# A change to a kernel

A Trainium2 kernel in raw Bass. Each change is traced through the code before it is run; then its result is given, and at the end why.

## The inputs

The reference program's inputs, by name, type and shape:

~~~text
x: float32 [50000, 128]
src: int32 [25000]
dst: int32 [25000]
edge_attr_9: float32 [25000, 9]
edge_type_16: int32 [25000]
edge_type_8: int32 [25000]
L0_gnn_weight: float32 [8, 128, 128]
L0_gnn_root: float32 [128, 128]
L0_gnn_bias: float32 [128]
L1_gnn_self_weight: float32 [128, 128]
L1_gnn_bases: float32 [2, 128, 128]
L1_gnn_base_weights: float32 [16, 2]
L2_gnn_w0: float32 [32, 1, 32]
L2_gnn_w1: float32 [32, 1, 32]
L2_gnn_w2: float32 [32, 1, 32]
L2_gnn_w3: float32 [32, 1, 32]
L2_gnn_w4: float32 [32, 1, 32]
L3_gnn_W_msg: float32 [128, 128]
L3_gnn_b_msg: float32 [128]
L3_gnn_W_att: float32 [256, 1]
L3_gnn_b_att: float32 [1]
L3_gnn_W_ih: float32 [384, 128]
L3_gnn_b_ih: float32 [384]
L3_gnn_W_hh: float32 [384, 128]
L3_gnn_b_hh: float32 [384]
L3_gnn_gamma: float32 [128]
L3_gnn_beta: float32 [128]
~~~

## The kernel

This version passes the check below. Parts that the changes do not touch are left out, as marked.

~~~python
import math
from contextlib import ExitStack
import numpy as np
import concourse.bass as bass
from concourse import mybir
from concourse.alu_op_type import AluOpType as ALU
F32 = mybir.dt.float32
I32 = mybir.dt.int32
ACT = mybir.ActivationFunctionType
AX_X = mybir.AxisListType.X
P = 128
N_NODES, D = 50000, 128
N_EDGES = 25000
J = 4
GROUP = J * P
GROUPS = -(-N_NODES // GROUP)
ROWS = GROUPS * GROUP
ITERS = -(-N_EDGES // GROUP)
TILES = ITERS * J
EDGES = TILES * P
# ... lines 21 to 25 left out
R0, R1, R2 = 8, 2, 9
N_TYPE16 = 16
PB = 512
# ... lines 29 to 74 left out
                out[p, 4 + j, 1:] = w121[i, j, :] * n1
    return out
NODE_TILES = ROWS // P
NT = 2 * J
LAST = ITERS - 1
# ... lines 80 to 85 stand in the diff
    full = spherical_constants()
    out = np.zeros((P, 7), np.float32)
    for p in range(P):
        if p < 32:
            assert all(abs(full[p, 1 + j, 1 + k]) < 1e-9 for j in range(3) for k in range(3) if j != k)
# ... lines 91 to 101 left out
class Step:
    def __init__(self, value, par, half):
        self.value, self.par, self.half = value, par, half
    def plus(self, n):
        return Step(self.value + n, (self.par + n) % 2, self.half + (self.par + n) // 2)
    def at_least(self, n):
        return not isinstance(self.value, int) or self.value >= n
def number(n):
    return Step(n, n % 2, n // 2)
def build(nc, x, src, dst, dst_next, dst_flat, type8_flat, attr, type16, type8, w_rel, root, bias, self_w, bases, base_w,
          w0, w1, w2, w3, w4, w_msg, b_msg, w_att, b_att, w_ihT, b_ih, w_hhT, b_hh, gamma, beta,
          sph, sph_cols, out):
    with ExitStack() as ctx:
# ... lines 115 to 117 left out
        def sems(*names):
            new = [nc.alloc_semaphore(name=n) for n in names]
            phase_sems.extend(new)
            return new
# ... lines 122 to 127 left out
        newT = table("newT", D, ROWS)
        passed = ctx.enter_context(nc.semaphore("passed"))
        def wait_apart(eng, sem, value):
            eng.wait_ge(sem, value)
            eng.sem_inc(passed, 1)
        def first(it):
            return isinstance(it, int) and it == 0
        ident = sb("ident", P, P)
# ... lines 136 to 140 left out
        wide = sb("wide", P, EDGES)
        dst_row = wide[:].bitcast(I32)
        dump_f = sb("dump_f", P, 1)
        repeat = sb("repeat", P, TILES)
        coef = sb("coef", P, TILES * R2)
        w_all = sb("w_all", P, R2 * P)
        b_row = sb("b_row", P, D)
        gx_flat, gd_flat = sb("gx", P, 2 * J * W), sb("gd", P, 2 * J * W)
        gx, gd = (t[:, 0:2 * J * D].rearrange("p (a j d) -> p a j d", a=2, j=J) for t in (gx_flat, gd_flat))
        hs = sb("hs", P, 2, J, D)
        hd = sb("hd", P, J, D)
        hT = sb("hT", P, GROUP)
        aT = sb("aT", P, GROUP)
        prod = sb("prod", P, 2, R2 * D)
        msg = sb("msg", P, J, D)
        comb = sb("comb", P, J, D)
        stats = sb("stats", P, 2 * J, 6)
        mv = sb("mv", P, 2 * J, 2)
        rstd, shift = sb("rstd", P, 2 * J), sb("shift", P, 2 * J)
# ... lines 160 to 245 stand in the diff
                    dve.bn_aggr(mv[:, 0, :], coef[:, 0:GROUPS * 6]).then_inc(v_s, 1)
                    dve.wait_ge(v_s, 1)
                    dve.tensor_scalar(std[:, 0:1], mv[:, 0, 1:2], EPS, None, ALU.add).then_inc(v_s, 1)
                    dve.wait_ge(sd_s, 1)
                    dve.reciprocal(rstd[:, 0:1], std[:, 0:1]).then_inc(v_s, 1)
                    dve.wait_ge(v_s, 3)
                    dve.tensor_tensor(gb[:, 2:3], rstd[:, 0:1], gb[:, 0:1], ALU.mult).then_inc(v_s, 1)
                    dve.wait_ge(v_s, 4)
                    dve.scalar_tensor_tensor(out=shift[:, 0:1], in0=mv[:, 0, 0:1], scalar=-1.0,
# ... lines 255 to 271 stand in the diff
            @block.sync
            def _(sp):
                sp.dma_start(src_i[:], src).then_inc(ld, 16)
                sp.dma_start(dst_i[:], dst).then_inc(ld, 16)
                sp.dma_start(b_row[:], bias.broadcast_to([P, D])).then_inc(ld, 16)
                sp.wait_ge(ld, 48)
            @block.gpsimd
            def _(pool):
                pool.memset(ident[:], 0.0).then_inc(const, 1)
                pool.wait_ge(const, 1)
                pool.affine_select(out=ident[:], in_=ident[:], compare_op=ALU.not_equal, fill=1.0,
                                   base=0, pattern=[[-1, P]], channel_multiplier=1).then_inc(const, 1)
            @block.vector
            def _(dve):
                dve.wait_ge(ld, 48)
                dve.tensor_copy(dst_f[:], dst_i[:]).then_inc(conv, 1)
                dve.wait_ge(conv, 1)
# ... lines 289 to 295 left out
        ld, const, step, picked, pe_done = sems("plan_ld", "plan_const", "plan_step", "plan_pick", "plan_pe")
        with nc.Block() as block:
# ... lines 298 to 316 left out
            def _(sp):
                ends_dram = dst_flat.rearrange("a (c p q) -> p c (a q)", c=2, p=HALF)[:, :, P - 1:P]
                with nc.allow_non_contiguous_dma(reason="one word for each edge tile"):
                    sp.dma_start(ends_i, ends_dram.rearrange("p c q -> p (c q)")).then_inc(ld, 16)
                sp.dma_start(next_i, dst_next).then_inc(ld, 16)
                sp.dma_start(by_edge_i, dst_flat.rearrange("a (c p q) -> p c (a q)", c=2, p=HALF)).then_inc(ld, 16)
                sp.wait_ge(ld, 48)
# ... lines 324 to 376 left out
            def _(pe):
# ... lines 378 to 381 left out
                for c in range(2):
                    mm = pe.matmul(psum[:, 1, c * HALF:(c + 1) * HALF], ones[0:HALF, :], diag[c],
# ... lines 384 to 388 left out
                for w in range(2):
                    for c in range(2):
                        mm = pe.matmul(psum[:, 3 + w, 0:NODE_TILES], by_edge[:, c * P:(c + 1) * P],
# ... lines 392 to 394 left out
        def sorted_program(own):
# ... lines 396 to 399 left out
            x1, x2, x3 = table("x1_w", ROWS, W), table("x2_w", ROWS, W), table("x3_w", ROWS, W)
            nx, nh = own_sb("nx", P, 2, NT, W), own_sb("nh", P, NT, D)
            gxw, gdw = (t[:].rearrange("p (a j d) -> p a j d", a=2, j=J) for t in (gx_flat, gd_flat))
            xb = gd[:].rearrange("p a j d -> p (a j) d")
            nhT = own_sb("nhT", P, 2, GROUP)
            res = own_sb("res", P, 2, NT, W)
            newT_now = res[:].rearrange("p a j d -> p a (j d)")[:, :, 0:NT * P]
            sel = own_sb("sel", P, 2, 2 * J, P)
            masked = own_sb("masked", P, R0, GROUP)
# ... lines 409 to 411 left out
            for q in "eno":
                st_of[q], mv_of[q] = own_sb(q + "_st", P, 2, NT, 6), own_sb(q + "_mv", P, 2, NT, 2)
                sd_of[q] = own_sb(q + "_sd", P, 2, NT)
                if q == "o":
                    rs_of[q], sh_of[q] = res[:, :, :, D], res[:, :, :, D + 1]
                else:
                    rs_of[q], sh_of[q] = own_sb(q + "_rs", P, 2, NT), own_sb(q + "_sh", P, 2, NT)
# ... lines 419 to 425 stand in the diff
                key = wide[:, 512:512 + TILES]
# ... lines 427 to 436 stand in the diff
                    sp.wait_ge(step, 4)
                    for c in range(2):
                        at = P + c * HALF * P
                        sp.dma_start(key_pad[:, at:at + HALF * P].rearrange("a (p q) -> p (a q)", q=P),
                                     flipped[:, c * P:(c + 1) * P]).then_inc(st, 16)
                    sp.wait_ge(st, 64)
                    def load(it, a):
                        sp.dma_start(rows[a], key_pad[:, bass.ds(it * GROUP, 6 * P)]
                                     .broadcast_to([P, 6 * P])).then_inc((k0, k1)[a], 16)
                    load(0, 0)
                    load(1, 1)
                    with sp.Fori(1, ITERS // 2) as m:
                        for a in range(2):
                            sp.wait_ge(dn, m * 2 + (a - 1))
# ... lines 451 to 456 stand in the diff
                    for c in range(2):
                        mm = pe.transpose(psum[0:HALF, 0, c * P:(c + 1) * P], key[:, c * HALF:(c + 1) * HALF],
                                          ident[:])
                    mm.then_inc(tr_s, 1)
                @block.vector
                def _(dve):
                    dve.memset(none, -1.0).then_inc(step, 1)
                    dve.wait_ge(ld, 16)
                    dve.tensor_copy(invcnt[:], kind_i).then_inc(step, 1)
                    dve.wait_ge(step, 2)
                    dve.scalar_tensor_tensor(out=key, in0=dst_f[:], scalar=float(R0), in1=invcnt[:],
                                             op0=ALU.mult, op1=ALU.add).then_inc(step, 1)
                    dve.wait_ge(tr_s, 1)
                    dve.tensor_copy(flipped, psum[0:HALF, 0, 0:2 * P]).then_inc(step, 1)
# ... lines 471 to 477 stand in the diff
                        dve.tensor_reduce(invcnt[:, bass.ds(it * J, J)], equal, AX_X, ALU.add).then_inc(dn, 1)
                        dve.wait_ge(dn, it + 1)
                    with dve.Fori(0, ITERS // 2) as m:
                        for a in range(2):
                            body(m * 2 + a, m, a)
                    body(ITERS - 1, ITERS // 2, 0)
# ... lines 484 to 496 left out
            def has(i, ahead):
                return not isinstance(i.value, int) or i.value + ahead <= LAST
# ... lines 499 to 514 left out
            def sums(pe, i, c, windows, bank, node_w):
                for j in range(J):
# ... lines 517 to 519 left out
                    for w in range(2):
                        mm = pe.matmul(o, sel[:, c, 2 * j + w, :],
                                       messages[:, bass.ds(windows[c * J + j] * D + w * D, D)],
                                       start=node_w is None and w == 0, stop=w == 1)
                return mm
            def fused(name, kind, x_in, x_out, weights, node_weight=None):
                dense = kind == 0 or kind == 1
                names = ["w", "ga0", "ga1", "nl0", "nl1", "st0", "st1", "kl0", "kl1", "index",
                         "e_stat", "e_mv", "e_var", "e_std", "e_rs", "e_sh",
# ... lines 529 to 535 stand in the diff
                n_w = len(weights) + (node_weight is not None)
                xin_w = D if kind == 0 else W
                gx_, nx_ = gxw[:, :, :, 0:xin_w], nx[:, :, :, 0:xin_w]
                row_tile = lambda tab, i: tab[bass.ds(i.value * (NT * P), NT * P), :].rearrange(
                    "(j p) d -> p j d", p=P)
                def stats_half(dve, which, n, q, tiles):
                    a = q.par
                    for k in range(n):
                        dve.bn_stats(st_of[which][:, a, k, :], tiles(k)).then_inc(s[which + "_stat"], 1)
# ... lines 545 to 551 left out
                def root_half(act, which, n, q):
                    act.wait_ge(s[which + "_var"], q.value + 1)
                    act.activation(sd_of[which][:, q.par, 0:n], sd_of[which][:, q.par, 0:n],
                                   ACT.Sqrt).then_inc(s[which + "_std"], 1)
                def scale_half(dve, which, n, q):
# ... lines 557 to 586 left out
                def sp_program(sp):
# ... lines 588 to 605 left out
                    def body(i):
                        if has(i, 3):
                            load_kinds(i.plus(3))
                        if has(i, 2):
                            load_nodes(i.plus(2))
                        sp.wait_ge(s["o_sh"], i.value + 1)
                        sp.dma_start(row_tile(x_out, i), res[:, i.par]).then_inc(st[i.par], 16)
                    steps(body)(sp)
                    sp.wait_ge(st[0], 16 * (LAST // 2 + 1))
                    sp.wait_ge(st[1], 16 * ((LAST + 1) // 2))
                def act_program(act):
                    def edge_relu(e):
# ... lines 618 to 621 left out
                            act.wait_ge(ga[a], e.half * 16 * J + 16 * J)
                        if e.at_least(2):
                            act.wait_ge(s["etr"], e.value - 1)
                        for k in range(J):
                            rs, sh = ((e_rs[:, a, k:k + 1], e_sh[:, a, k:k + 1]) if kind == 0 else
# ... lines 627 to 634 stand in the diff
                            if kind == 0:
                                act.activation(messages[:, bass.ds(t * D, D)], psum[:, 1, k * D:(k + 1) * D],
                                               ACT.Copy, scale=invcnt[:, bass.ds(t, 1)]).then_inc(s["msg"], 1)
                            elif kind == 1:
                                if k == 0 and e.at_least(1):
                                    act.wait_ge(s["msg"], e.value * J)
                                act.activation(prod[:, 0, k * D:(k + 1) * D],
                                               psum[:, 1, k * D:(k + 1) * D],
                                               ACT.Copy, scale=coef[:, bass.ds(t * R1, 1)]).then_inc(s["part"], 1)
                            else:
                                act.wait_ge(s["emm"], t + 1)
                                if k >= 2 or e.at_least(1):
                                    act.wait_ge(s["msg"], t - 1)
                                act.activation(product(k % 2)[:, :, 4], psum[:, (1, 4)[k % 2], 0:D], ACT.Copy,
                                               scale=coef[:, bass.ds(t * R2, 1)]).then_inc(s["part"], 1)
                    def node_relu(i):
# ... lines 651 to 656 left out
                        for k in range(NT):
                            rs, sh = ((n_rs[:, i.par, k:k + 1], n_sh[:, i.par, k:k + 1]) if kind == 0 else
                                      (nx_[:, i.par, k, D:D + 1], nx_[:, i.par, k, D + 1:D + 2]))
                            act.activation(nh[:, k, :], nx_[:, i.par, k, 0:D], ACT.Relu, bias=sh,
                                           scale=rs).then_inc(s["nh"], 1)
                    def node_evacuate(i, c):
                        act.wait_ge(s["ntr"], i.value * 2 + (c + 1))
                        if i.at_least(1):
                            act.wait_ge(s["ndone"], i.value * 2 + (c - 1))
                        act.activation(nhT[:, c, :], psum[:, 3 + c, :], ACT.Copy).then_inc(s["nev"], 1)
                    def next_relus(i):
                        if kind == 0:
                            if has(i, 3):
                                root_half(act, "e", J, i.plus(3))
                            if has(i, 1):
                                root_half(act, "n", NT, i.plus(1))
                        if has(i, 3):
# ... lines 674 to 695 stand in the diff
                def product(half):
# ... lines 697 to 702 stand in the diff
                        if kind == 0:
                            dve.wait_ge(kl[e.par], e.half * 16 + 16)
                            for r in range(R0):
                                dve.scalar_tensor_tensor(out=masked[:, r, :], in0=kinds[:, e.par, :],
                                                         scalar=float(r), in1=psum[:, 0, :], op0=ALU.is_equal,
                                                         op1=ALU.mult).then_inc(s["emask"], 1)
                        else:
                            dve.tensor_copy(hT[:], psum[:, 0, :]).then_inc(s["eev"], 1)
                    def edge_messages(e):
# ... lines 712 to 740 left out
                            dve.tensor_reduce(out, z, AX_X, ALU.add).then_inc(s["msg"], 1)
                    def residual(i, c):
# ... lines 743 to 751 left out
                        dve.tensor_tensor(res[:, i.par, c * J:(c + 1) * J, 0:D],
                                          psum[:, 5 + c, :].rearrange("p (j d) -> p j d", j=J),
                                          base, ALU.add).then_inc(s["res"], 1)
                    def next_stats(i):
# ... lines 756 to 759 left out
                        if has(i, 1):
                            q = i.plus(1)
                            dve.wait_ge(nl[q.par], q.half * 16 + 16)
                            stats_half(dve, "n", NT, q, lambda k: nx_[:, q.par, k, :])
                    def next_scales(i):
                        if has(i, 3):
                            scale_half(dve, "e", J, i.plus(3))
                        if has(i, 1):
                            scale_half(dve, "n", NT, i.plus(1))
# ... lines 769 to 776 stand in the diff
                            stats_half(dve, "e", J, e, lambda k: gx_[:, e.par, k, :])
                            scale_half(dve, "e", J, e)
                        bring_hT(e)
                        if kind != 0:
                            edge_messages(e)
# ... lines 782 to 807 stand in the diff
                    def edge_transpose(e):
                        if e.at_least(1):
# ... lines 810 to 834 stand in the diff
                            else:
                                if k >= 2 or e.at_least(1):
                                    pe.wait_ge(s["msg"], e.value * J + (k - 1))
                                pe.matmul(psum[:, (1, 4)[k % 2], 0:D], h, w_all[:, 0:D], start=True, stop=True)
                                mm = pe.matmul(psum[:, 2 + k % 2, C_W1:C_END], h, w_all[:, C_W1:C_END],
                                               start=True, stop=True)
                            mm.then_inc(s["emm"], 1)
                    def node_transpose(i, c):
                        if i.at_least(1):
                            pe.wait_ge(s["nev"], i.value * 2 + (c - 1))
                        for k in range(J):
                            pe.wait_ge(s["nh"], i.value * NT + (c * J + k + 1))
                            mm = pe.transpose(psum[:, 3 + c, k * P:(k + 1) * P], nh[:, c * J + k, :], ident[:])
                        mm.then_inc(s["ntr"], 1)
                    def node_sums(i, c, windows):
                        ready(pe, s["msg"], s["sel"], i, c)
                        if dense:
                            pe.wait_ge(s["nev"], i.value * 2 + (c + 1))
# ... lines 853 to 878 stand in the diff
                    block.gpsimd(pool_program)
                    block.scalar(act_program)
                    block.vector(dve_program)
                    block.tensor(pe_program)
                end_phase()
            def gated_layer(x_in):
                names = ["w", "bias", "sums", "ga0", "ga1", "nl0", "nl1", "st0", "st1", "index", "eh", "etr", "eev", "emm",
                         "dot", "att", "sig", "part", "msg", "sel", "nh", "ntr", "nev", "agg", "base", "atr",
                         "aT", "gate", "t1", "t2", "n", "d", "dz", "new", "res"]
                s = dict(zip(names, sems(*[f"s3_{n}" for n in names])))
                ga, nl, st = ([s[f"{q}{a}"] for a in range(2)] for q in ("ga", "nl", "st"))
# ... lines 890 to 897 left out
                BANK_R, BANK_Z, BANK_NH, BANK_NI = (2, 4), (3, 5), 6, 7
# ... lines 899 to 915 left out
                    def body(i):
                        if has(i, 4):
                            gather(i.plus(4))
# ... lines 919 to 929 left out
                    def body(i):
                        if has(i, 2):
                            load_nodes(i.plus(2))
                        sp.wait_ge(s["new"], i.value * 2 + 2)
                        sp.dma_start(newT[:, bass.ds(i.value * (NT * P), NT * P)],
                                     newT_now[:, i.par]).then_inc(st[i.par], 16)
# ... lines 936 to 954 left out
                    def edge_messages(e):
                        act.wait_ge(s["part"], e.value + 1)
                        act.wait_ge(s["sig"], e.value + 1)
                        for k in range(J):
                            act.activation(messages[:, bass.ds((e.value * J + k) * D, D)],
                                           prod[:, 0, k * D:(k + 1) * D], ACT.Copy,
                                           scale=att_s[:, e.par, 2, k:k + 1]).then_inc(s["msg"], 1)
# ... lines 962 to 1043 left out
                    def bring_hT(e):
                        dve.wait_ge(s["etr"], e.value + 1)
                        if e.at_least(1):
                            dve.wait_ge(s["emm"], e.value)
                        dve.tensor_copy(hT[:], psum[:, 0, :]).then_inc(s["eev"], 1)
# ... lines 1049 to 1088 left out
                    dve.tensor_tensor(bvec[:, 6:8], bvec[:, 0:2], bvec[:, 3:5], ALU.add).then_inc(s["bias"], 1)
# ... lines 1090 to 1118 left out
                def pe_program(pe):
                    def edge_transpose(e):
                        for k in range(J):
                            pe.wait_ge(s["eh"], e.value * 2 * J + (k + 1))
                            mm = pe.transpose(psum[:, 0, k * P:(k + 1) * P], hs[:, e.par, k, :], ident[:])
                        mm.then_inc(s["etr"], 1)
                    def edge_products(e):
                        pe.wait_ge(s["eev"], e.value + 1)
                        for k in range(J):
                            mm = pe.matmul(psum[:, 1, k * D:(k + 1) * D], hT[:, k * P:(k + 1) * P],
                                           w_all[:, 0:D], start=True, stop=True)
                        mm.then_inc(s["emm"], 1)
                    def half(i, c, windows):
# ... lines 1132 to 1134 left out
                        for k in range(J):
                            pe.wait_ge(s["nh"], i.value * NT + (c * J + k + 1))
                            mm = pe.transpose(psum[:, BANK_Z[c], k * P:(k + 1) * P], nh[:, c * J + k, :], ident[:])
# ... lines 1138 to 1150 left out
                        for k in range(J):
                            mm = pe.transpose(psum[:, 0, k * P:(k + 1) * P], summed[:, k * P:(k + 1) * P], ident[:])
# ... lines 1153 to 1168 left out
                    def body(i):
                        windows = load_windows(i, mybir.EngineType.PE)
                        half(i, 0, windows)
                        half(i, 1, windows)
                        if has(i, 3):
                            edge_transpose(i.plus(3))
                    steps(body)(pe)
                with nc.Block() as block:
                    block.sync(sp_program)
                    block.gpsimd(pool_program)
                    block.scalar(act_program)
                    block.vector(dve_program)
                    block.tensor(pe_program)
# ... lines 1182 to 1188 stand in the diff
            pairs = spherical_pairs()
            with nc.Block() as block:
                spread = prod[:, 0, 0:5 * 32].rearrange("p (k w) -> p k w", k=5)
                sph_s = prod[:, 1, 0:R2 * 4].rearrange("p (m c) -> p m c", m=R2)
                cols_s = prod[:, 1, 64:71]
                at3 = coef[:].rearrange("p (t m) -> p t m", m=R2)
                mix3 = mix[:].rearrange("p (t c) -> p t c", c=9)
                @block.sync
                def _(sp):
                    sp.dma_start(prod[:, 1, 0:R2 * 4], sph.rearrange("p m c -> p (m c)")).then_inc(ld, 16)
                    sp.dma_start(cols_s, sph_cols).then_inc(ld, 16)
                    sp.dma_start(coef[:], attr).then_inc(ld, 16)
# ... lines 1201 to 1239 left out
        def general(own):
            before = sb("before", P, P, keep=own)
            onehot = sb("onehot", P, TILES, R0, keep=own)
            same = sb("same", P, J, P, keep=own)
            x1, x2, x3 = table("x1", ROWS, D), table("x2", ROWS, D), table("x3", ROWS, D)
            agg, counts = table("agg", ROWS, D), table("counts", ROWS, R0)
            ld, const, step, rep = sems("gen_ld", "gen_const", "gen_step", "gen_rep")
            with nc.Block() as block:
                @block.sync
                def _(sp):
                    sp.dma_start(dst_row[:], dst_flat.broadcast_to([P, EDGES])).then_inc(ld, 16)
                    sp.dma_start(coef[:, 0:TILES].bitcast(I32), type8).then_inc(ld, 16)
                    sp.dma_start(w_all[:, 0:R0 * P].rearrange("p (r o) -> p r o", r=R0),
                                 w_rel.rearrange("r i o -> i r o")).then_inc(ld, 16)
                    sp.wait_ge(ld, 48)
                @block.gpsimd
                def _(pool):
                    pool.memset(before[:], 1.0).then_inc(const, 1)
                    pool.iota(dump_f[:], [[0, 1]], base=DUMP, channel_multiplier=1,
                              allow_small_or_imprecise_dtypes=True).then_inc(const, 1)
                    pool.wait_ge(const, 2)
                    pool.affine_select(out=before[:], in_=before[:], compare_op=ALU.is_gt, fill=0.0,
                                       base=0, pattern=[[-1, P]], channel_multiplier=1).then_inc(const, 1)
# ... lines 1263 to 1294 left out
                def _(dve):
                    dve.memset(gx[:], 0.0).then_inc(zs, 1)
# ... lines 1297 to 1328 left out
                def _(pe):
                    with pe.Fori(0, ITERS) as it:
                        for k in range(J):
                            pe.wait_ge(eq_s, it * J + (k + 1))
                            pe.matmul(psum[:, 0, k * R0:(k + 1) * R0], same[:, k, :],
                                      onehot[:, bass.ds(it * J + k, 1), :].rearrange("p a r -> p (a r)"),
                                      start=True, stop=True).then_inc(pe_s, 1)
# ... lines 1336 to 1369 left out
                    def body(it, pair, a):
                        dve.wait_ge((cg0, cg1)[a], pair * (16 * J) + 16 * J)
                        dve.tensor_copy(cnt[:, bass.ds(it * (J * R0), J * R0)].rearrange("p (j r) -> p j r", j=J),
                                        gx[:, a, :, 0:R0]).then_inc(cc, 1)
# ... lines 1374 to 1669 left out
                def _(sp):
                    sp.dma_start(w_all[:, 0:D], w_msg).then_inc(ld3, 16)
                    sp.dma_start(w_all[:, D:2 * D], b_msg.broadcast_to([P, D])).then_inc(ld3, 16)
                    sp.dma_start(w_all[:, 2 * D:4 * D], w_att.broadcast_to([P, 2 * D])).then_inc(ld3, 16)
                    sp.dma_start(w_all[:, 4 * D:4 * D + 1], b_att.broadcast_to([P, 1])).then_inc(ld3, 16)
                    sp.wait_ge(ld3, 64)
# ... lines 1676 to 1830 left out
~~~

## The check

Each version is built for the chip and then run in the instruction-level simulator with its race detector on. The run must end, and the outputs must be finite and agree with the reference within bounds. A version can fail by a data race, a semaphore race, a deadlock, NaN or inf, wrong values, a read of memory that it has not written, or a refusal by the build. The simulator fills memory that was never written with NaN and refuses most reads of bytes that still belong to an earlier tile.

## Change 1, to the kernel above

~~~diff
--- before.py
+++ after.py
@@ -80,6 +80,8 @@
 assert NODE_TILES == NT * ITERS and TILES % 2 == 0
 HALF = TILES // 2
 BAD_MAX = 1 << 23
+SLOTS = 7
+assert ITERS % SLOTS == 0 and 2 * SLOTS * NT * P <= EDGES
 W = D + 2
 C_W1, C_W3, C_W4, C_END = 128, 160, 256, 352
 def spherical_columns():
@@ -160,86 +162,93 @@
         std = sb("std", P, 2 * J)
         att = sb("att", P, 3, J)
         psum = ctx.enter_context(nc.psum_tensor("psum", [P, 8, PB], F32))
+        def pick_coefficients(eng, done, kind, types, picked):
+            acc = coef[:, 0:TILES * R1].rearrange("p (t b) -> p t b", b=R1)
+            eng.memset(coef[:, 0:TILES * R1], 0.0).then_inc(done, 1)
+            eng.wait_ge(done, 1)
+            n = 1
+            for r in range(N_TYPE16):
+                for b in range(R1):
+                    w = types[:, r * R1 + b:r * R1 + b + 1]
+                    eng.tensor_scalar(picked[:, :, b], kind, float(r), w, ALU.is_equal, ALU.mult).then_inc(done, 1)
+                n += R1
+                eng.wait_ge(done, n)
+                for b in range(R1):
+                    eng.tensor_tensor(acc[:, :, b], acc[:, :, b], picked[:, :, b], ALU.add).then_inc(done, 1)
+                n += R1
+                eng.wait_ge(done, n)
         def basis_coefficients(name, picked):
             ld1, c1 = sems(name + "_ld", name + "_step")
             with nc.Block() as block:
-                kind, acc = repeat[:].bitcast(I32), coef[:, 0:TILES * R1].rearrange("p (t b) -> p t b", b=R1)
-                bw = prod[:, 0, 0:N_TYPE16 * R1]
+                kind, types = repeat[:].bitcast(I32), prod[:, 0, 0:N_TYPE16 * R1]
                 @block.sync
                 def _(sp):
                     sp.dma_start(kind, type16).then_inc(ld1, 16)
-                    sp.dma_start(bw, base_w.broadcast_to([P, N_TYPE16 * R1])).then_inc(ld1, 16)
+                    sp.dma_start(types, base_w.broadcast_to([P, N_TYPE16 * R1])).then_inc(ld1, 16)
                     sp.dma_start(w_all[:, 0:R1 * D].rearrange("p (b o) -> p b o", b=R1),
                                  bases.rearrange("b i o -> i b o")).then_inc(ld1, 16)
                     sp.wait_ge(ld1, 48)
                 @block.vector
                 def _(dve):
                     dve.wait_ge(ld1, 48)
-                    dve.memset(coef[:, 0:TILES * R1], 0.0).then_inc(c1, 1)
-                    dve.wait_ge(c1, 1)
-                    n = 1
-                    for r in range(N_TYPE16):
-                        for b in range(R1):
-                            w = bw[:, r * R1 + b:r * R1 + b + 1]
-                            dve.tensor_scalar(picked[:, :, b], kind, float(r), w, ALU.is_equal,
-                                              ALU.mult).then_inc(c1, 1)
-                        n += R1
-                        dve.wait_ge(c1, n)
-                        for b in range(R1):
-                            dve.tensor_tensor(acc[:, :, b], acc[:, :, b], picked[:, :, b], ALU.add).then_inc(c1, 1)
-                        n += R1
-                        dve.wait_ge(c1, n)
+                    pick_coefficients(dve, c1, kind, types, picked)
             end_phase()
         gate_w = sb("gate_w", P, 6 * D)
         wi, wh = gate_w[:, 0:3 * D], gate_w[:, 3 * D:6 * D]
         bvec = att[:].rearrange("p a b -> p (a b)")
         bn_st = coef[:, 0:GROUPS * 6].rearrange("p (g c) -> p g c", c=6)
         def last_phase(name, x3):
-            (f_ld, v_s, sd_s, ld0, ld1_, st0, st1, y_s, tr_s, res_s) = sems(
-                *[f"{name}_{n}" for n in ("ld", "v", "sd", "ld0", "ld1", "st0", "st1", "y", "tr", "res")])
-            loaded, stored = (ld0, ld1_), (st0, st1)
+            (f_ld, v_s, sd_s, y_s, tr_s, res_s, *dma) = sems(
+                *[f"{name}_{n}" for n in ("ld", "v", "sd", "y", "tr", "res")],
+                *[f"{name}_{n}{a}" for n in ("ld", "st") for a in range(SLOTS)])
+            loaded, stored = dma[:SLOTS], dma[SLOTS:]
             gb = att[:].rearrange("p a b -> p (a b)")
+            step_w = NT * P
+            slot = [wide[:, 2 * a * step_w:2 * (a + 1) * step_w] for a in range(SLOTS)]
+            rows = [t[:, 0:step_w] for t in slot]
+            updT = [t[:, step_w:2 * step_w] for t in slot]
+            row_tile = lambda tab, g: tab[bass.ds(g * step_w, step_w), 0:D].rearrange(
+                "(j p) d -> p j d", p=P)
+            banks = lambda a: psum[:, 2 * (a % 3):2 * (a % 3) + 2, :]
+            def laps(engine, body):
+                for a in range(SLOTS):
+                    body(a, a, 0)
+                with engine.Fori(1, ITERS // SLOTS) as lap:
+                    for a in range(SLOTS):
+                        body(lap * SLOTS + a, a, lap)
             with nc.Block() as block:
                 @block.sync
                 def _(sp):
                     sp.dma_start(gb[:, 0:1], gamma).then_inc(f_ld, 16)
                     sp.dma_start(gb[:, 1:2], beta).then_inc(f_ld, 16)
-                    sp.sem_inc(res_s, 2)
-                    with sp.Fori(0, GROUPS // 2) as it:
-                        for a in range(2):
-                            g = it * 2 + a
-                            sp.wait_ge(res_s, g + 1)
-                            sp.dma_start(gx[:, a], x3[bass.ds(g * GROUP, GROUP), 0:D]
-                                         .rearrange("(j p) d -> p j d", p=P)).then_inc(loaded[a], 16)
-                            sp.dma_start(gd[:, a].rearrange("p j d -> p (j d)"),
-                                         newT[:, bass.ds(g * GROUP, GROUP)]).then_inc(loaded[a], 16)
+                    def load(g, a, lap):
+                        if not first(lap):
+                            sp.wait_ge(stored[a], lap * 16)
+                        sp.dma_start(updT[a], newT[:, bass.ds(g * step_w, step_w)]).then_inc(loaded[a], 16)
+                        sp.dma_start(rows[a].rearrange("p (j d) -> p j d", d=D), row_tile(x3, g)
+                                     ).then_inc(loaded[a], 16)
+                    laps(sp, load)
                 @block.scalar
                 def _(act):
                     act.wait_ge(v_s, 2)
                     act.activation(std[:, 0:1], std[:, 0:1], ACT.Sqrt).then_inc(sd_s, 1)
                     act.wait_ge(v_s, 5)
-                    with act.Fori(0, GROUPS // 2) as it:
-                        for a in range(2):
-                            g = it * 2 + a
-                            act.wait_ge(loaded[a], it * 32 + 32)
-                            act.activation(hs[:, a].rearrange("p j d -> p (j d)"),
-                                           gd[:, a].rearrange("p j d -> p (j d)"), ACT.Identity,
-                                           bias=gb[:, 3:4], scale=gb[:, 2:3]).then_inc(y_s, 1)
-                            act.wait_ge(res_s, g + 3)
-                            act.dma_start(out[bass.ds(g * GROUP, GROUP), :].rearrange("(j p) d -> p j d", p=P),
-                                          comb[:] if a else msg[:]).then_inc(stored[a], 16)
-                    for q in stored:
-                        act.wait_ge(q, 16 * (GROUPS // 2))
+                    def scaled(g, a, lap):
+                        act.wait_ge(loaded[a], lap * 32 + 32)
+                        act.activation(updT[a], updT[a], ACT.Identity, bias=gb[:, 3:4], scale=gb[:, 2:3]
+                                       ).then_inc(y_s, 1)
+                    laps(act, scaled)
                 @block.tensor
                 def _(pe):
-                    with pe.Fori(0, GROUPS // 2) as it:
-                        for a in range(2):
-                            g = it * 2 + a
-                            pe.wait_ge(y_s, g + 1)
-                            pe.wait_ge(res_s, g + 1)
-                            for k in range(J):
-                                mm = pe.transpose(psum[:, a, k * P:(k + 1) * P], hs[:, a, k, :], ident[:])
-                            mm.then_inc(tr_s, 1)
+                    def flip(g, a, lap):
+                        pe.wait_ge(y_s, g + 1)
+                        if not first(lap) or a >= 3:
+                            pe.wait_ge(res_s, g if a == 0 else g - 2)
+                        for k in range(NT):
+                            mm = pe.transpose(banks(a)[:, k // J, k % J * P:(k % J + 1) * P],
+                                              updT[a][:, k * P:(k + 1) * P], ident[:])
+                        mm.then_inc(tr_s, 1)
+                    laps(pe, flip)
                 @block.vector
                 def _(dve):
                     dve.wait_ge(f_ld, 32)
@@ -255,17 +264,21 @@
                                              in1=gb[:, 2:3], op0=ALU.mult, op1=ALU.mult).then_inc(f_ld, 1)
                     dve.wait_ge(f_ld, 33)
                     dve.tensor_tensor(gb[:, 3:4], gb[:, 1:2], shift[:, 0:1], ALU.add).then_inc(v_s, 1)
-                    def body(it):
-                        for a in range(2):
-                            g = it * 2 + a
-                            dve.wait_ge(tr_s, g + 1)
-                            if not first(it):
-                                dve.wait_ge(stored[a], it * 16)
-                            dve.tensor_tensor((comb if a else msg)[:].rearrange("p j d -> p (j d)"), psum[:, a, :],
-                                              gx[:, a].rearrange("p j d -> p (j d)"), ALU.add).then_inc(res_s, 1)
-                    body(0)
-                    with dve.Fori(1, GROUPS // 2) as it:
-                        body(it)
+                    def add(g, a, lap):
+                        dve.wait_ge(loaded[a], lap * 32 + 32)
+                        dve.wait_ge(tr_s, g + 1)
+                        dve.tensor_tensor(rows[a], banks(a).rearrange("p b q -> p (b q)"), rows[a],
+                                          ALU.add).then_inc(res_s, 1)
+                    laps(dve, add)
+                @block.gpsimd
+                def _(pool):
+                    def store(g, a, lap):
+                        wait_apart(pool, res_s, g + 1)
+                        pool.dma_start(row_tile(out, g), rows[a].rearrange("p (j d) -> p j d", d=D)
+                                       ).then_inc(stored[a], 16)
+                    laps(pool, store)
+                    for q in stored:
+                        pool.wait_ge(q, 16 * (ITERS // SLOTS))
             end_phase()
         ld, const, conv = sems("set_ld", "set_const", "set_conv")
         with nc.Block() as block:
@@ -419,7 +432,7 @@
             e_rs, e_sh, n_rs, n_sh = rs_of["e"], sh_of["e"], rs_of["n"], sh_of["n"]
             mix = masked[:].rearrange("p r q -> p (r q)")[:, 0:TILES * 9]
             att_s = own_sb("att_s", P, 2, 3, J)
-            ld, st, step, tr_s, cnt_s, k0, k1, dn = sems("key_ld", "key_st", "key_step", "key_tr", "key_cnt",
+            ld, ld16, coef_s, st, step, tr_s, cnt_s, k0, k1, dn = sems("key_ld", "key_ld16", "key_coef", "key_st", "key_step", "key_tr", "key_cnt",
                                                          "key_k0", "key_k1", "key_dn")
             with nc.Block() as block:
                 kind_i = wide[:, 0:TILES].bitcast(I32)
@@ -427,10 +440,14 @@
                 flipped = wide[0:HALF, 1024:1024 + 2 * P]
                 rows = [wide[:, 2048 + 1024 * a:2048 + 1024 * a + 6 * P] for a in range(2)]
                 equal = wide[:, 4096:4096 + J * 3 * P].rearrange("p (j q) -> p j q", j=J)
+                kind16, types, picked = (wide[:, 8704:8704 + TILES].bitcast(I32), wide[:, 9216:9216 + N_TYPE16 * R1],
+                                         wide[:, 9728:9728 + TILES * R1].rearrange("p (t b) -> p t b", b=R1))
                 none = wide[0:1, 8192:8192 + P]
                 @block.sync
                 def _(sp):
                     sp.dma_start(kind_i, type8).then_inc(ld, 16)
+                    sp.dma_start(kind16, type16).then_inc(ld16, 16)
+                    sp.dma_start(types, base_w.broadcast_to([P, N_TYPE16 * R1])).then_inc(ld16, 16)
                     sp.wait_ge(step, 1)
                     sp.dma_start(key_pad[:, 0:P], none).then_inc(st, 16)
                     sp.dma_start(key_pad[:, P + EDGES:2 * P + EDGES], none).then_inc(st, 16)
@@ -451,6 +468,10 @@
                             load(m * 2 + a, a)
                     sp.wait_ge(dn, ITERS - 2)
                     load(ITERS - 1, 0)
+                @block.gpsimd
+                def _(pool):
+                    pool.wait_ge(ld16, 32)
+                    pick_coefficients(pool, coef_s, kind16, types, picked)
                 @block.tensor
                 def _(pe):
                     pe.wait_ge(step, 3)
@@ -471,7 +492,7 @@
                     def body(it, half, a):
                         dve.wait_ge((k0, k1)[a], half * 16 + 16)
                         for k in range(J):
-                            ins = dve.tensor_scalar(equal[:, k, :], rows[a][:, k * P:(k + 3) * P],
+                            dve.tensor_scalar(equal[:, k, :], rows[a][:, k * P:(k + 3) * P],
                                                     key[:, bass.ds(it * J + k, 1)], None,
                                                     ALU.is_equal).then_inc(cnt_s, 1)
                         dve.wait_ge(cnt_s, it * J + J)
@@ -529,7 +550,7 @@
                          "n_stat", "n_mv", "n_var", "n_std", "n_rs", "n_sh",
                          "o_stat", "o_mv", "o_var", "o_std", "o_rs", "o_sh",
                          "eh", "etr", "eev", "emask", "emm", "part", "msg", "nh", "ntr", "nev", "sel",
-                         "ndone", "res", "xb", "mul"]
+                         "ndone", "res", "xb", "mul", "zero"]
                 s = dict(zip(names, sems(*[f"{name}_{n}" for n in names])))
                 ga, nl, st, kl = ([s[f"{q}{a}"] for a in range(2)] for q in ("ga", "nl", "st", "kl"))
                 node_w = w_all[:, R0 * P:(R0 + 1) * P]
@@ -627,8 +648,8 @@
                                       (gx_[:, a, k, D:D + 1], gx_[:, a, k, D + 1:D + 2]))
                             act.activation(hs[:, a, k, :], gx_[:, a, k, 0:D], ACT.Relu, bias=sh,
                                            scale=rs).then_inc(s["eh"], 1)
-                    def edge_messages(e):
-                        for k in range(J):
+                    def edge_messages(e, tiles=range(J)):
+                        for k in tiles:
                             t = e.value * J + k
                             if kind in (0, 1) and k == 0:
                                 act.wait_ge(s["emm"], e.value * J + J)
@@ -674,22 +695,41 @@
                             edge_relu(i.plus(3))
                         if dense and has(i, 1):
                             node_relu(i.plus(1))
+                    def edge_evacuate(e):
+                        if kind == 2:
+                            act.wait_ge(s["etr"], e.value + 1)
+                            if e.at_least(1):
+                                act.wait_ge(s["emm"], e.value * J)
+                            act.activation(hT[:], psum[:, 0, :], ACT.Copy).then_inc(s["eev"], 1)
+                    if kind == 2:
+                        act.wait_ge(s["zero"], 1)
                     for e in (number(0), number(1)):
                         if kind == 0:
                             root_half(act, "e", J, e)
                         edge_relu(e)
+                        edge_evacuate(e)
                         edge_messages(e)
                     next_relus(number(-1))
+                    edge_evacuate(number(2))
                     def body(i):
                         if dense:
                             node_evacuate(i, 0)
                             node_evacuate(i, 1)
+                        if kind == 2:
+                            if has(i, 2):
+                                edge_messages(i.plus(2), (0, 1))
+                            next_relus(i)
+                            if has(i, 2):
+                                edge_messages(i.plus(2), (2, 3))
+                            if has(i, 3):
+                                edge_evacuate(i.plus(3))
+                            if i.at_least(1):
+                                root_half(act, "o", NT, i.plus(-1))
+                            return
                         if i.at_least(1):
                             root_half(act, "o", NT, i.plus(-1))
-                        if kind != 0 and has(i, 2):
-                            edge_messages(i.plus(2))
                         next_relus(i)
-                        if kind == 0 and has(i, 2):
+                        if has(i, 2):
                             edge_messages(i.plus(2))
                     steps(body)(act)
                     root_half(act, "o", NT, number(LAST))
@@ -697,6 +737,8 @@
                     return prod[:, half, 0:5 * D].rearrange("p (o c) -> p o c", c=5)
                 def dve_program(dve):
                     def bring_hT(e):
+                        if kind == 2:
+                            return
                         dve.wait_ge(s["etr"], e.value + 1)
                         if e.at_least(1):
                             dve.wait_ge(s["emm"], e.value * J)
@@ -769,8 +811,8 @@
                     if n_w:
                         dve.wait_ge(s["w"], 16 * n_w)
                     if kind == 2:
-                        dve.memset(prod[:], 0.0).then_inc(s["eev"], 1)
-                        dve.wait_ge(s["eev"], 1)
+                        dve.memset(prod[:], 0.0).then_inc(s["zero"], 1)
+                        dve.wait_ge(s["zero"], 1)
                     for e in (number(0), number(1)):
                         if kind == 0:
                             dve.wait_ge(ga[e.par], 16 * J)
@@ -782,26 +824,36 @@
                     if kind == 0:
                         next_stats(number(-1))
                         next_scales(number(-1))
+                    else:
+                        bring_hT(number(2))
                     for c in range(2):
                         selections(dve, s["sel"], s["ndone"], number(0), c)
+                    def result_stats(i):
+                        wait_apart(dve, s["res"], i.value * 2 + 2)
+                        stats_half(dve, "o", NT, i, lambda k: res[:, i.par, k, 0:D])
                     def body(i):
-                        if has(i, 2):
+                        if kind == 2 and has(i, 2):
+                            edge_messages(i.plus(2))
+                        if kind == 0 and has(i, 2):
                             bring_hT(i.plus(2))
+                        if i.at_least(1):
+                            result_stats(i.plus(-1))
                         if kind == 0:
                             next_stats(i)
-                        elif has(i, 2):
-                            edge_messages(i.plus(2))
+                        if i.at_least(1):
+                            scale_half(dve, "o", NT, i.plus(-1))
                         if kind == 0:
                             next_scales(i)
-                        if i.at_least(1):
-                            scale_half(dve, "o", NT, i.plus(-1))
+                        if kind == 1 and has(i, 3):
+                            bring_hT(i.plus(3))
                         for c in range(2):
                             residual(i, c)
                             if has(i, 1):
                                 selections(dve, s["sel"], s["ndone"], i.plus(1), c)
-                        wait_apart(dve, s["res"], i.value * 2 + 2)
-                        stats_half(dve, "o", NT, i, lambda k: res[:, i.par, k, 0:D])
+                            if kind == 1 and c == 0 and has(i, 2):
+                                edge_messages(i.plus(2))
                     steps(body)(dve)
+                    result_stats(number(LAST))
                     scale_half(dve, "o", NT, number(LAST))
                     dve.wait_ge(s["o_sh"], ITERS)
                 def pe_program(pe):
@@ -810,25 +862,27 @@
                             if kind == 0:
                                 pe.wait_ge(s["emask"], e.value * R0)
                             else:
-                                pe.wait_ge(s["eev"], e.value + eev_first)
+                                pe.wait_ge(s["eev"], e.value)
                         for k in range(J):
                             pe.wait_ge(s["eh"], e.value * J + (k + 1))
                             mm = pe.transpose(psum[:, 0, k * P:(k + 1) * P], hs[:, e.par, k, :], ident[:])
                         mm.then_inc(s["etr"], 1)
-                    def edge_products(e):
+                    def edge_products(e, tiles=range(J)):
                         if kind != 2 and e.at_least(1):
                             pe.wait_ge(s["msg"], e.value * J)
-                        if kind != 0:
-                            pe.wait_ge(s["eev"], e.value + (1 + eev_first))
-                        for k in range(J):
+                        if kind == 0:
+                            for r in range(R0):
+                                pe.wait_ge(s["emask"], e.value * R0 + (r + 1))
+                                for k in range(J):
+                                    mm = pe.matmul(psum[:, 1, k * D:(k + 1) * D], masked[:, r, k * P:(k + 1) * P],
+                                                   w_all[:, r * P:(r + 1) * P], start=r == k == 0,
+                                                   stop=(r, k) == (R0 - 1, J - 1))
+                            mm.then_inc(s["emm"], J)
+                            return
+                        pe.wait_ge(s["eev"], e.value + 1)
+                        for k in tiles:
                             h = hT[:, k * P:(k + 1) * P]
-                            if kind == 0:
-                                for r in range(R0):
-                                    if k == 0:
-                                        pe.wait_ge(s["emask"], e.value * R0 + (r + 1))
-                                    mm = pe.matmul(psum[:, 1, k * D:(k + 1) * D], masked[:, r, k * P:(k + 1) * P],
-                                                   w_all[:, r * P:(r + 1) * P], start=r == 0, stop=r == R0 - 1)
-                            elif kind == 1:
+                            if kind == 1:
                                 for b in range(R1):
                                     mm = pe.matmul(psum[:, 1 + b, k * D:(k + 1) * D], h,
                                                    w_all[:, b * D:(b + 1) * D], start=True, stop=True)
@@ -853,26 +907,30 @@
                         if i.at_least(1):
                             pe.wait_ge(s["res"], i.value * 2 + (c - 1))
                         sums(pe, i, c, windows, 5 + c, node_w if dense else None).then_inc(s["ndone"], 1)
-                    def next_transposes(i):
-                        if has(i, 3):
-                            edge_transpose(i.plus(3))
+                    def node_transposes(i):
                         if dense and has(i, 1):
                             node_transpose(i.plus(1), 0)
                             node_transpose(i.plus(1), 1)
-                    eev_first = 1 if kind == 2 else 0
                     if n_w:
                         pe.wait_ge(s["w"], 16 * n_w)
                     for e in (number(0), number(1)):
                         edge_transpose(e)
                         edge_products(e)
-                    next_transposes(number(-1))
+                    edge_transpose(number(2))
+                    node_transposes(number(-1))
                     def body(i):
                         windows = load_windows(i, mybir.EngineType.PE)
+                        if kind == 2 and has(i, 2):
+                            edge_products(i.plus(2), (0, 1))
                         node_sums(i, 0, windows)
                         if has(i, 2):
-                            edge_products(i.plus(2))
+                            edge_products(i.plus(2), (2, 3) if kind == 2 else range(J))
+                        if kind != 0 and has(i, 3):
+                            edge_transpose(i.plus(3))
                         node_sums(i, 1, windows)
-                        next_transposes(i)
+                        if kind == 0 and has(i, 3):
+                            edge_transpose(i.plus(3))
+                        node_transposes(i)
                     steps(body)(pe)
                 with nc.Block() as block:
                     block.sync(sp_program)
@@ -1182,7 +1240,6 @@
                 end_phase()
             fused("s0", 0, x, x1, [(w_all[:, 0:R0 * P].rearrange("p (r o) -> p r o", r=R0),
                                     w_rel.rearrange("r i o -> i r o"))], root)
-            basis_coefficients("s1c", masked[:, 0, 0:TILES * R1].rearrange("p (t b) -> p t b", b=R1))
             fused("s1", 1, x1, x2, [(w_all[:, 0:R1 * D].rearrange("p (b o) -> p b o", b=R1),
                                      bases.rearrange("b i o -> i b o"))], self_w)
             ld, step, acc = sems("s2_ld", "s2_step", "s2_acc")
~~~

### Trace

1. Hunks in order.
 - Constants: `SLOTS = 7` and an assert.
 - `pick_coefficients`: factored out of `basis_coefficients`, with the engine as an argument.
 - `last_phase`: 7 slots in `wide`, bank pairs `2 * (a % 3)`, semaphores `ld0..6` and `st0..6`, stores issued from gpsimd.
 - Key phase: `ld16` and `coef_s` added, three new ranges of `wide`, a gpsimd program that writes `coef`.
 - `fused`: semaphore `zero`; for kind 2 ACT writes `hT`; messages split by tile; output stats delayed by one body; kind 0 matmuls reordered with one `start`; kind 1 brings `hT` one step earlier.
 - The call of `basis_coefficients("s1c", ...)` is removed.

2. Constants. `GROUPS` = 98, `ROWS` = 50176, `ITERS` = 49, `TILES` = 196, `EDGES` = 25088. 49 % 7 = 0 and 2·7·8·128 = 14336 ≤ 25088. Both asserts hold.

3. `last_phase` slots. A slot is 2048 floats: `rows` the first 1024, `updT` the second. 49 steps of 1024 rows make 50176.
 - Lap 0 of slot 0 loads twice, so `loaded[0]` = 32. ACT waits 32, scales `updT` in place and increments `y_s`. PE waits `y_s >= 1`, makes 8 transposes, then `tr_s` = 1. DVE waits both, adds into `rows`, `res_s` = 1. Pool waits 1 and stores, `stored[0]` = 16.
 - Lap 1: SP waits `stored[0] >= 16` before reloading. Could it overwrite `updT` under PE? The chain tr_s, res_s, stored runs after PE's read. Closed for lap 6 too (wait 96, final total 112 = 16·7).
 - Two DMAs share `loaded[a]`, but every wait takes the full 32 of a lap, and the next pair starts only after `stored`.

4. `last_phase` banks. Slots 0,3,6 use banks 0-1; 1,4 use 2-3; 2,5 use 4-5. Does slot 0 after slot 6 collide? At g = 7 PE waits `res_s >= 7`, that is add 6 done. At g = 8 the former user of banks 2-3 is g = 4, and the wait is 6 ≥ 5. At g = 9 the former user is g = 5, wait 7 ≥ 6. At g = 10 it is g = 7, wait 8. In lap 0, g = 3 waits 1 and g = 6 waits 4. All closed. The add reads one PSUM input across two banks, which the Trainium skill (advanced engine details) says one instruction may do, and its other input is SBUF.

5. Removed blocks in `last_phase`. The `sem_inc(res_s, 2)` offset goes with the old `g + 3` waits; the new counts start at zero throughout. ACT's final waits on `stored` move to Pool over all seven. `gb[:, 3:4]` is still guarded by `v_s >= 5`.

6. Key phase ranges in `wide`: 0-196, 512-708, 1024-1280, 2048-2816, 3072-3840, 4096-5632, 8192-8320; the new ones are 8704-8900, 9216-9248, 9728-10120. No overlap. Pool waits `ld16 >= 32`, both loads. In `pick_coefficients` the memset is waited for, then each round waits n = 3, 5, ..., so add follows select and the next select follows the add. Operands are all SBUF, legal for Pool memory. The Trainium skill does not say whether Pool's `tensor_scalar` takes this mix of scalars; a small risk remains.

7. Does `coef` survive to s1? In `fused` kind 0 the printed code uses `invcnt`, and `coef` only for kinds 1 and 2. `attr` is loaded into `coef` after s1. The removed call also loaded `w_all`, but `fused("s1")` lists the same bases among its weights. Lines 484 to 496 are left out; no printed line disturbs `coef`.

8. Kind 0 products. `start=r == k == 0` is true only for r = 0, k = 0. Are columns for k = 1..3 then added to stale sums? The PSUM page of the Trainium skill says first_mm clears the bits of the whole bank, and later groups on disjoint columns overwrite where the bit is clear. So r = 0 overwrites and r = 1..7 adds. `emm` jumps by J = 4 on the last matmul; ACT waits e·4+4 and DVE e·4, consistent. The Trainium skill's key constraints mention compute increments by 1, while an increment of 4 is printed here on a matmul; a residual refusal risk, since no refusal follows from a line.

9. Kind 2 counts. `zero` replaces the first `eev`; ACT waits it before touching `prod`. `eev` is now ACT's alone. PE transpose e waits `eev >= e`, products wait e + 1, evacuation waits `etr >= e+1` and `emm >= 4e`. Start: e = 0 gives eev 1, e = 1 gives 2, then `edge_evacuate(number(2))` waits `etr >= 3`, supplied by `edge_transpose(number(2))`, which needs eev 2 and the relu in `next_relus(number(-1))`, already issued. Closed.

10. Kind 2 body, i = 5: PE products(7, 0-1) need msg 27, 28 (from body 4), then node_sums(5,0) (res 9, from body 4), products(7, 2-3) need msg 29, 30, then transpose(8). DVE runs edge_messages(7) first, so it feeds 29 and 30. ACT does messages 0-1, relu(8), messages 2-3, evacuate(8) with emm ≥ 32, then root_half(4), whose variance DVE made in `result_stats`. Does DVE's scale_half(4) block PE? PE's waits for transpose(8) need only ACT's relu. No cycle. At i = 46 only `i.plus(2)` remains; at 48 neither, and the final stats follow the loop.

11. Kind 1 body, i = 5: DVE result_stats(4), scale_half(4) (ACT root after evacuations of ntr 11, 12 and ndone ≤ 10, all earlier), bring_hT(8) needs etr 9 and emm 32: PE node_sums(5,0), products(7) with msg 28 and eev 8 from body 4, transpose(8) with relus ACT issues in body 5. Then residual(5,0), edge_messages(7), residual(5,1). node_sums(5,1) may need messages(7); they are issued before residual(5,1). Overwrite of `hT` waits products(7). Closed at the last bodies through `has(i, 3)`.

12. Delayed stats. Could residual(i) overwrite `res` before result_stats(i-1)? They use opposite parities and stats come first on DVE. The store waits `o_sh >= i+1`, still produced in body i+1, and after the loop for LAST.

13. Forecast. No race, cycle or wrong count follows from printed lines. The riskiest new access is `hT` written by ACT under PE's reads, closed by `act.wait_ge(s["emm"], e.value * J)`. Remaining doubt lies in builder acceptance of the Pool operands and the increment of J.

Verdict before the run: it passes the check (chance of passing: 80 in 100).

### Result

The version passed the check.

## Why change 1 passed

A near version failed with a data race:

~~~text
RaceCondition: Single-core race (core 0)
WRITE(prod) without proper synchronization with prior op WRITE(prod) which is DVE instruction #4658, but this WRITE is only synchronized with DVE instructions through #4657.
Prior Instruction I-8054 : DVE Memset out=[dt.float32@prod_set:[[2304, 128], [1, 2304]]] mode=Const constant=0  update:S[s2_zero]++1
Current Instruction I-7755 : ACT Activation wait:S[s2_emm]>=1 out=[dt.float32@prod_set+4:[[2304, 128], [5, 128]]] in=[dt.float32@psum_set+512:[[4096, 128], [1, 128]], 0, dt.float32@coef_set:[[1764, 128], [1, 1]], 0] func=ActivationFunctionType.Copy  update:S[s2_part]++1
~~~

From that version to this one:

~~~diff
--- before.py
+++ after.py
@@ -702,4 +702,6 @@
                                 act.wait_ge(s["emm"], e.value * J)
                             act.activation(hT[:], psum[:, 0, :], ACT.Copy).then_inc(s["eev"], 1)
+                    if kind == 2:
+                        act.wait_ge(s["zero"], 1)
                     for e in (number(0), number(1)):
                         if kind == 0:
~~~

The place where the near version broke is kind 2's clearing of `prod`. DVE writes all of it with `dve.memset(prod[:], 0.0).then_inc(s["zero"], 1)`, and ACT then writes `product(k % 2)[:, :, 4]`, the same bytes at step 5.

Before the change, the memset raised `eev`, and DVE itself filled `hT`. PE's `pe.wait_ge(s["eev"], e.value + (1 + eev_first))` therefore asked for 2 at e = 0, so `emm` came after the memset, and ACT's wait on `emm` inherited that order.

Now `edge_evacuate` makes `eev` on ACT. For the first product the chain is ACT to PE to ACT, and no link contains the memset. DVE's own `dve.wait_ge(s["zero"], 1)` does not hold ACT back. `act.wait_ge(s["zero"], 1)`, ahead of the first two edges, does.

The near version lacks exactly that wait. Its message names the pair: the DVE Memset I-8054 that updates `s2_zero`, and the ACT Copy I-7755 into `prod_set+4` that waits only for `s2_emm` to reach 1. The rule comes from the message, with the language's requirement of cross-engine waits: a write must be ordered after another engine's earlier write to the same bytes.

The trace in hindsight. The forecast was right. Step 9 decided it, in "ACT waits it before touching `prod`", and its "`eev` is now ACT's alone" says that the old chain through DVE had gone, though not that this chain was what had ordered ACT's writes to `prod` after the memset. Step 13 ranked the `hT` write as riskiest, while the near version's failure was on `prod`; its `emm` wait does protect `hT`.



The pass settles, for this builder and simulator, step 6's doubt about the Pool operands and step 8's about an increment of J; the chip was not run.

Steps 7, 10 and 11 partly rest on left-out lines: what runs before s1, where the variance is made, and which messages `ready` demands.

To carry over. When a copy moves from one engine to another, check which initial writes were ordered only through the old engine's semaphore. Each other engine that writes the same bytes then needs a wait that reaches the initial write.
